# A change to a kernel

A Trainium2 kernel in raw Bass. Each change is traced through the code before it is run; then its result is given, and at the end why.

## The inputs

The reference program's inputs, by name, type and shape:

~~~text
x: float32 [1, 512, 512]
ctx_1024: float32 [1, 8192, 512]
itok_BxS_0_4095: int32 [1, 512]
itok_BxS2_1_4095: int32 [1, 8192]
L0_xattn_W_q: float32 [512, 512]
L0_xattn_b_q: float32 [512]
L0_xattn_W_kv: float32 [512, 1024]
L0_xattn_b_kv: float32 [1024]
L0_xattn_W_o: float32 [512, 512]
L0_xattn_b_o: float32 [512]
L0_attn_w_qkv: float32 [512, 1536]
L0_attn_w_o: float32 [512, 512]
L0_attn_log_scale: float32 [16]
L0_ffn_router_w: float32 [32, 512]
L0_ffn_router_bias: float32 [32]
L0_ffn_gate_w: float32 [32, 128, 512]
L0_ffn_up_w: float32 [32, 128, 512]
L0_ffn_down_w: float32 [32, 512, 128]
L0_ffn_sgate_w: float32 [512, 512]
L0_ffn_sup_w: float32 [512, 512]
L0_ffn_sdown_w: float32 [512, 512]
~~~

## The kernel

This version passes the check below. Parts that the changes do not touch are left out, as marked.

~~~python
import math
from contextlib import ExitStack
import concourse.bass as bass
from concourse import mybir
F32 = mybir.dt.float32
F32R = mybir.dt.float32r
I32 = mybir.dt.int32
ALU = mybir.AluOpType
ACT = mybir.ActivationFunctionType
AX = mybir.AxisListType.X
T = 512
D = 512
NKEY = 8192
NCH = 16
NE = 36
SCALE = 1.0 / math.sqrt(32.0)
EPS = 1e-5
MAGIC = 12582912.0
INV2PI = 0.15915494309189535
P2A = 6.28125
P2B = 0.0019350051879882812
P2C = 3.019915981956753e-07
HALF_PI = 1.5707963267948966
NEG = -1.0e30
class Engine:
    def __init__(self, e, sem):
        self.e, self.sem, self.n, self.seen = e, sem, 0, {}
    def wait(self, *marks):
        for m in marks:
            if m is None:
                continue
            if isinstance(m, list):
                self.wait(*m)
                continue
            sem, value = m
            if self.seen.get(id(sem), 0) < value:
                self.e.wait_ge(sem, value)
                self.seen[id(sem)] = value
    def sig(self, ins):
        self.n += 1
        ins.then_inc(self.sem, 1)
        return (self.sem, self.n)
    def last(self):
        return (self.sem, self.n) if self.n else None
class Lane:
    def __init__(self, sem):
        self.sem, self.n = sem, 0
    def dma(self, q, out, in_):
        out, in_ = (a.bitcast(F32) if a.dtype == F32R else a for a in (out, in_))
        q.e.dma_start(out, in_).then_inc(self.sem, 16)
        self.n += 16
        return (self.sem, self.n)
def build(nc, A, out):
    top = ExitStack()
    with top:
        def sem(name):
            return top.enter_context(nc.semaphore(name))
        PE = Engine(nc.tensor, sem("pe_done"))
        DV = Engine(nc.vector, sem("dve_done"))
        AC = Engine(nc.scalar, sem("act_done"))
        PL = Engine(nc.gpsimd, sem("pool_done"))
        SP = Engine(nc.sync, sem("sp_done"))
        lanes = []
        def lane(name):
            lanes.append(Lane(sem(name)))
            return lanes[-1]
        def stack():
            st = ExitStack()
            def sb(name, shape, dt=F32):
                return st.enter_context(nc.sbuf_tensor(name, shape, dt))
            return st, sb
        def barrier():
            marks = [x.last() for x in (PE, DV, AC, PL)] + [(l.sem, l.n) for l in lanes if l.n]
            for x in (PE, DV, AC, PL, SP):
                x.wait(marks)
        def split(src, hi, lo, ready, free=None, lo_engine=None):
            AC.wait(ready, free)
            m = AC.sig(nc.scalar.copy(hi, src))
            x = lo_engine or DV
            x.wait(ready, free, m)
            return x.sig(x.e.tensor_tensor(lo, src, hi.bitcast(F32), ALU.subtract))
        def mm3(o, lh, ll, rh, rl, nk, first=True, last=True, between=None):
            for k in range(nk):
                nc.tensor.matmul(o, lh(k), rh(k), start=first and k == 0, stop=False)
                nc.tensor.matmul(o, lh(k), rl(k), start=False, stop=False)
                ins = nc.tensor.matmul(o, ll(k), rh(k), start=False, stop=last and k == nk - 1)
                if between and k < nk - 1:
                    between()
            return ins
        kscr = nc.dram_tensor("kscr", (4, NCH, 2, 128, 512), F32, kind="Internal").ap()
        vscr = nc.dram_tensor("vscr", (NCH, 128, 4, 512), F32, kind="Internal").ap()
        cscr = nc.dram_tensor("cscr", (8, 2, 2, 16, 2, 512), F32, kind="Internal").ap()
        qscr = nc.dram_tensor("qscr", (4, 128, 4, 512), F32, kind="Internal").ap()
        wscr = nc.dram_tensor("wscr", (NE, 512), F32, kind="Internal").ap()
        PS = top.enter_context(nc.psum_tensor("PS", [128, 8, 512], F32))
        base, sbp = stack()
        ident = sbp("ident", [128, 128])
        cst = sbp("cst", [128, 48])
        ones = sbp("ones", [128, 32])
        X = sbp("X", [128, 4, 512])
# ... lines 101 to 105 left out
        l_c = lane("l_const")
        l_a = lane("l_a")
        l_b = lane("l_b")
        l_w = lane("l_w")
        t_const = l_c.dma(SP, ident[:, :], A["c_ident"])
        t_const = l_c.dma(SP, cst[:, :], A["cst"])
        t_x = l_a.dma(SP, X[:, :, :], A["x"].rearrange("o (t p) d -> p (o t) d", p=128))
# ... lines 113 to 115 left out
        def layernorm_T(src, xn, hT, lT, ready, free=None):
            DV.wait(ready)
            for t in range(4):
                m = DV.sig(nc.vector.bn_stats(st6[:, t, :], src[:, t, :]))
            DV.wait(m)
            for t in range(4):
                m = DV.sig(nc.vector.bn_aggr(mv[:, t, :], st6[:, t, :]))
            AC.wait(m, t_eps)
            m = AC.sig(nc.scalar.activation(rstd[:, :], mv[:, :, 1], ACT.Sqrt, bias=epst[:, 0:1]))
            DV.wait(m)
            m = DV.sig(nc.vector.reciprocal(rstd[:, :], rstd[:, :]))
            DV.wait(m, free)
            norm = []
            for t in range(4):
                norm.append(DV.sig(nc.vector.tensor_scalar(xn[:, t, :], src[:, t, :], mv[:, t, 0:1], rstd[:, t:t + 1],
                                                           ALU.subtract, ALU.mult)))
            return transpose_split(lambda t, c: xn[:, t, c * 128:(c + 1) * 128], hT, lT, norm, free)
        def transpose_split(blk, hT, lT, ready, free=None):
            PE.wait(ready, t_const, free)
            tr = []
            for c in range(4):
                for t in range(4):
                    ins = nc.tensor.transpose(PS[:, c, t * 128:(t + 1) * 128], blk(t, c), ident[:, :])
                tr.append(PE.sig(ins))
            done = []
            for c in range(4):
                done.append(split(PS[:, c, :], hT[:, c, :], lT[:, c, :], tr[c], free))
            return done
        cross, sbc = stack()
        mpart = sbc("mpart", [128, 16, 4, NCH])
        s1, sb1 = stack()
        qh = sb1("qh", [128, 4, 512], F32R)
        ql = sb1("ql", [128, 4, 512], F32R)
        Wh = sb1("Wh", [128, 4, 1024], F32R)
        Wl = sb1("Wl", [128, 4, 1024], F32R)
        Qbd = sb1("Qbd", [128, 16, 512], F32R)
        def write_parts(q, ln, parts, first=0):
            for i, p_ in enumerate(parts):
                m_ = ln.dma(q, qscr[first + i], p_[:, :, :])
            return m_
        def stack_rows(q, ln, dst, which):
            for i, w_ in enumerate(which):
                m_ = ln.dma(q, dst[32 * i:32 * i + 32, :, :],
                            qscr[w_].rearrange("(p h) g n -> p (h g n)", h=4))
            return m_
# ... lines 161 to 227 left out
        def swap(q, ln, dst, src):
            ln.dma(q, dst[0:64, :, :], src[64:128, :, :])
            return ln.dma(q, dst[64:128, :, :], src[0:64, :, :])
# ... lines 231 to 245 left out
        l_q = lane("l_q")
# ... lines 247 to 269 left out
        def load_y(c):
            if c < NCH:
                SP.wait(yhm.get(c - 1), ylm.get(c - 1))
                yin[c] = l_y.dma(SP, y[0][:, :, :], A["y"][c].rearrange("p (k n) -> p k n", k=4))
        def load_cs(c):
            if c < NCH:
                SP.wait(rope_done.get(c - 2))
                csm[c] = l_cs[c % 2].dma(SP, cs[c % 2][:, :, :],
                                         cscr[c // 2, c % 2].rearrange("s f t n -> (s f) (t n)")
                                         .rearrange("(p r) m -> p r m", r=1).to_broadcast([32, 4, 1024]))
        def split_y(c):
            if c >= NCH:
                return
            AC.wait(yin[c], k_use.get(c - 2))
            yhm[c] = AC.sig(nc.scalar.copy(yh[c % 2][:, :, :], y[0][:, :, :]))
            PL.wait(yin[c], k_use.get(c - 2), yhm[c])
            ylm[c] = PL.sig(nc.gpsimd.tensor_tensor(yl[c % 2][:, :, :], y[0][:, :, :], yh[c % 2][:, :, :].bitcast(F32),
                                                    ALU.subtract))
        def max_pair(c, i):
            h, qp = i // 2, i % 2
            g = h // 4
            b = pairs[0] % 3
            pairs[0] += 1
            PE.wait(khm[c, g], maxfree[b])
            for t in range(2):
                qt = 2 * qp + t
                ins = nc.tensor.matmul(PS[:, 2 * b + t, :], Qbd[:, h, qt * 128:(qt + 1) * 128], kh[c % 2][:, g, :],
                                       start=True, stop=True)
            m = PE.sig(ins)
            DV.wait(m)
            maxfree[b] = DV.sig(nc.vector.tensor_reduce(mpart[:, 4 * (h % 4) + g, 2 * qp:2 * qp + 2, c], PS[:, 2 * b:2 * b + 2, :],
                                                        AX, ALU.max))
            return m
# ... lines 303 to 307 left out
        for c in range(NCH + 1):
            todo = [(c - 1, i) for i in range(32)] if c >= 1 else []
            kev, ropes = [], []
            if c < NCH:
# ... lines 312 to 314 left out
                for u in range(8):
# ... lines 316 to 318 left out
                    H, L = yh[c % 2], yl[c % 2]
                    def between():
                        if todo:
                            max_last[c - 1] = max_pair(*todo.pop(0))
# ... lines 323 to 334 left out
                    if u < 4:
                        AC.wait(rope_done.get(c - 1))
                        m = AC.sig(nc.scalar.activation(kr[:, u, :], PS[:, 6 + b, :], ACT.Identity,
                                                        bias=cst[:, 12 + u:13 + u]))
                        kev.append(m)
                    else:
                        AC.wait(v_out.get(c - 1))
                        m = AC.sig(nc.scalar.copy(vo[0][:, u - 4, :], PS[:, 6 + b, :]))
                        vlast = m
                    bank[1][b] = m
                    if u == 3:
                        SP.wait(kev)
                        t_sw = swap(SP, l_sw, ks, kr)
                        PL.wait(kev, csm[c])
                        cosb = cs[c % 2][:, 0, :]
                        sinb = cs[c % 2][:, 1, :]
                        PL.wait(t_sw)
                        for g in range(4):
                            a = PL.sig(nc.gpsimd.tensor_tensor(kr[:, g, :], kr[:, g, :], cosb, ALU.mult))
                            b_ = PL.sig(nc.gpsimd.tensor_tensor(ks[:, g, :], ks[:, g, :], sinb, ALU.mult))
                            PL.wait(a, b_)
                            ropes.append(PL.sig(nc.gpsimd.tensor_tensor(kr[:, g, :], kr[:, g, :], ks[:, g, :], ALU.add)))
                    between()
                SP.wait(vlast)
                v_out[c] = l_vo.dma(SP, vscr[c], vo[0][:, :, :])
                AC.wait(max_last.get(c - 2), kh_out.get(c - 2))
                for g in range(4):
                    AC.wait(ropes[g])
                    khm[c, g] = AC.sig(nc.scalar.copy(kh[c % 2][:, g, :], kr[:, g, :]))
                PL.wait(khm[c, 3], kl_out.get(c - 1))
                rope_done[c] = PL.sig(nc.gpsimd.tensor_tensor(kl[:, :, :], kr[:, :, :], kh[c % 2][:, :, :].bitcast(F32),
                                                              ALU.subtract))
# ... lines 367 to 370 left out
                kh_out[c] = kl_out[c]
            else:
                for x in todo:
                    max_pair(*x)
        barrier()
        s1b.close()
        s1.close()
        R = [sbc(f"R{i}", [128, 4, 512], F32R) for i in range(4)]
        cs2 = sbc("cs2", [128, 2, 4, 512])
        s2, sb2 = stack()
        Qs = sb2("Qs", [128, 16, 512], F32R)
        nm = sb2("nm", [128, 16, 4])
        nmT = sb2("nmT", [16, 512], F32R)
        kp = [sb2(f"kp{i}", [128, 4, 512], F32R) for i in range(3)]
        vt = [sb2(f"vt{i}", [128, 4, 128]) for i in range(3)]
        P = [sb2(f"P{i}", [128, 4, 512]) for i in range(4)]
        acc = [[sb2(f"acc{g}{i}", [128, 4, 512]) for i in range(2)] for g in range(2)]
        rec = sb2("rec", [128, 512])
        on = [sb2(f"on{i}", [128, 512]) for i in range(2)]
        pr2 = sb2("pr2", [128, 512])
        tm2 = sb2("tm2", [128, 512])
        n2 = sb2("n2", [128, 512])
        ex = sb2("ex", [128, 4])
        l_k = [lane(f"l_k{i}") for i in range(3)]
        l_v = [lane(f"l_v{i}") for i in range(3)]
        t_qst = stack_rows(SP, l_q, Qs, (0, 1, 0))
        m = DV.sig(nc.vector.tensor_reduce(nm[:, :, :], mpart[:, :, :, :], AX, ALU.max, negate=True))
        PE.wait(m)
        for qt in range(4):
            ins = nc.tensor.transpose(PS[0:16, 0, qt * 128:(qt + 1) * 128], nm[:, :, qt], ident[:, :])
        m = PE.sig(ins)
        AC.wait(m)
        t_nmT = AC.sig(nc.scalar.copy(nmT[:, :], PS[0:16, 0, :]))
        for i in range(3):
            t_k1 = PL.sig(nc.gpsimd.memset(kp[i][96:97, :, :].bitcast(F32), 1.0))
        NB = 4 * NCH
        kin, vin, qk_use, pv_use = {}, {}, {}, {}
        def load_k(n):
            if n >= NB:
                return
            g, c = n // NCH, n % NCH
            i = n % 3
            SP.wait(pv_use.get(n - 3), qk_use.get(n - 3))
            kin[n] = l_k[i].dma(SP, kp[i][0:64, :, :], kscr[g, c, 0].rearrange("(r p h) n -> r p (h n)", r=1, h=4)
                                .to_broadcast([2, 32, 2048]))
            kin[n] = l_k[i].dma(SP, kp[i][64:96, :, :], kscr[g, c, 1].rearrange("(p h) n -> p (h n)", h=4))
            vin[n] = l_v[i].dma(SP, vt[i][:, :, :], vscr[c][:, :, g * 128:(g + 1) * 128])
# ... lines 418 to 423 left out
        t_ex = AC.sig(nc.scalar.activation(ex[:, :], cst[:, 4:8], ACT.Exp))
        PL.wait(t_pos, t_ex, t_k1)
        def pool(ins):
            m_ = PL.sig(ins)
            PL.wait(m_)
            return m_
        pool(nc.gpsimd.tensor_scalar(pr2[:, :], n2[:, :], cst[:, 2:3], None, ALU.mult))
# ... lines 431 to 442 left out
        O, DEN = PS[:, 6, :], PS[:, 7, :]
        ofree = dfree = None
        LAG = 2
# ... lines 446 to 449 left out
        def on_pe(kt):
            return kt % 8 == 7
        def denominators(g):
            PE.wait(accm[64 * g + 62], accm[64 * g + 61])
            for i in range(2):
                for hd in range(4):
                    ins = nc.tensor.matmul(PS[32 * hd:32 * hd + 32, 7, :], ones[:, :], acc[g % 2][i][:, hd, :],
                                           start=False, stop=i == 1)
            accfree[g % 2] = final[g] = PE.sig(ins)
        def outputs(g):
            DV.wait(final[g])
            m_ = DV.sig(nc.vector.reciprocal(rec[:, :], DEN))
            DV.wait(m_, onm[g])
            free = m_
            o = on[g % 2]
            m_ = DV.sig(nc.vector.tensor_tensor(o[:, :], o[:, :], rec[:, :], ALU.mult))
            DV.wait(m_)
            m_ = DV.sig(nc.vector.tensor_scalar(o[:, :], o[:, :], cst[:, 16 + g:17 + g], None, ALU.add))
            DV.wait(m_)
            m_ = DV.sig(nc.vector.tensor_copy(R[0][:, g, :], o[:, :]))
            DV.wait(m_)
            return free, DV.sig(nc.vector.tensor_tensor(R[1][:, g, :], o[:, :], R[0][:, g, :].bitcast(F32), ALU.subtract))
        onm, out_done = {}, {}
        for s in range(total + LAG + 4):
            if s < total:
# ... lines 475 to 479 left out
                for pr in range(2):
# ... lines 481 to 488 left out
                    if j == 3:
                        qk_use[n] = m
                    AC.wait(m, Pfree.get(s - 4), accm.get(s - 4))
                    expm[s, pr] = spfree[b] = AC.sig(nc.scalar.activation(
                        P[s % 4][:, 2 * pr:2 * pr + 2, :], PS[:, 2 * b:2 * b + 2, :], ACT.Exp, scale=SCALE))
                if not on_pe(kt):
# ... lines 495 to 498 left out
                    if nth < 2:
                        DV.wait(accfree[g % 2], t_wos if g == 1 else None)
                        accm[s] = DV.sig(nc.vector.tensor_copy(a[:, :, :], P[s % 4][:, :, :]))
                    else:
# ... lines 503 to 529 left out
            if z >= 64 and z % 64 == 2:
                dfree, t_ot = outputs(z // 64 - 1)
        barrier()
        s2.close()
        me, sbe = stack()
        W = [sbe(f"We{i}", [128, 1536]) for i in range(3)]
        V2 = sbe("V2", [128, 4, 512])
        l_e = [lane(f"l_e{i}") for i in range(3)]
        def project(extra):
            done = []
            for qt in range(4):
                PE_m = PE.sig(mm3(PS[:, qt, :], lambda k: R[0][:, k, qt * 128:(qt + 1) * 128],
                                  lambda k: R[1][:, k, qt * 128:(qt + 1) * 128],
                                  lambda k: R[2][:, k, :], lambda k: R[3][:, k, :], 4))
                DV.wait(PE_m)
                m_ = DV.sig(nc.vector.tensor_tensor(X[:, qt, :], X[:, qt, :], PS[:, qt, :], ALU.add))
                if extra is not None:
                    DV.wait(m_)
                    m_ = DV.sig(nc.vector.tensor_tensor(X[:, qt, :], X[:, qt, :], extra, ALU.add))
                done.append(m_)
            return done, PE_m
        sz, sbw = stack()
        bo = sbw("bo", [128, 512])
        xn2 = sbw("xn2", [128, 4, 512])
        qk = [sbw(f"qk{i}", [128, 4, 512]) for i in range(2)]
        w3 = [sbw(f"w3{i}", [128, 4, 512]) for i in range(3)]
        w3h = [sbw(f"w3h{i}", [128, 4, 512], F32R) for i in range(2)] + [R[2]]
        w3l = [sbw(f"w3l{i}", [128, 4, 512], F32R) for i in range(2)] + [R[3]]
        qkh = sbw("qkh", [128, 4, 512], F32R)
        qkl = sbw("qkl", [128, 4, 512], F32R)
        t = l_c.dma(SP, bo[:, :], A["b_o"].to_broadcast([128, 512]))
        DV.wait(t)
        l_w3 = [lane(f"l_w3{i}") for i in range(3)]
        t_w3 = [l_w3[p_].dma(SP, w3[p_][:, :, :], A["w_qkv"].rearrange("(k p) n -> p k n", p=128)[:, :, p_ * 512:(p_ + 1) * 512])
                for p_ in range(3)]
        for e in range(3):
            l_e[e].dma(SP, W[e][:, :], A["w_e"][e])
        t_x, t_used = project(bo[:, :])
        AC.wait(t_ang2)
        m = AC.sig(nc.scalar.activation(cs2[:, 0, :, :], cs2[:, 1, :, :], ACT.Abs))
        AC.wait(m, t_eps)
        AC.sig(nc.scalar.activation(cs2[:, 1, :, :], cs2[:, 1, :, :], ACT.Sin))
        t_sin = AC.sig(nc.scalar.activation(cs2[:, 0, :, :], cs2[:, 0, :, :], ACT.Sin, scale=-1.0, bias=hpi[:, 0:1]))
        PL.wait(t_sin)
        t_cs2 = PL.sig(nc.gpsimd.tensor_scalar(cs2[:, 1, :, :], cs2[:, 1, :, :], cst[:, 1:2], None, ALU.mult))
        t_ws = [split(w3[p_][:, :, :], w3h[p_][:, :, :], w3l[p_][:, :, :], t_w3[p_], t_used if p_ == 2 else None, PL)
                for p_ in range(3)]
        t_xT = layernorm_T(X, xn2, R[0], R[1], t_x)
        qks = None
        rot = None
        for part in range(3):
            PE.wait(t_ws[part], t_xT)
            evs = []
            for u in range(4):
                o = PS[:, 4 + u, :]
                if part:
                    PE.wait(prev[u])
                if part < 2:
                    ins = mm3(o, lambda k: w3h[part][:, k, u * 128:(u + 1) * 128],
                              lambda k: w3l[part][:, k, u * 128:(u + 1) * 128],
                              lambda k: R[0][:, k, :], lambda k: R[1][:, k, :], 4)
                else:
                    ins = mm3(o, lambda k: R[0][:, k, u * 128:(u + 1) * 128], lambda k: R[1][:, k, u * 128:(u + 1) * 128],
                              lambda k: w3h[2][:, k, :], lambda k: w3l[2][:, k, :], 4)
                AC.wait(PE.sig(ins))
                if part == 0:
                    ins = nc.scalar.mul(qk[0][:, u, :], o, SCALE)
                else:
                    ins = nc.scalar.copy((qk[1] if part == 1 else V2)[:, u, :], o)
                evs.append(AC.sig(ins))
            prev = evs
            if part < 2:
                SP.wait(evs, rot)
                x = qk[part]
                t = swap(SP, l_b, xn2, x)
                PL.wait(evs, t_cs2, t)
                a = PL.sig(nc.gpsimd.tensor_tensor(x[:, :, :], x[:, :, :], cs2[:, 0, :, :], ALU.mult))
                DV.wait(t, t_cs2)
                b = DV.sig(nc.vector.tensor_tensor(xn2[:, :, :], xn2[:, :, :], cs2[:, 1, :, :], ALU.mult))
                DV.wait(a, b)
                rot = DV.sig(nc.vector.tensor_tensor(x[:, :, :], x[:, :, :], xn2[:, :, :], ALU.add))
                m = split(x[:, :, :], qkh[:, :, :], qkl[:, :, :], rot, qks)
                SP.wait(m)
                qks = write_parts(SP, l_q, (qkh, qkl), 2 * part)
        barrier()
        sz.close()
        s4, sb4 = stack()
        QK = [sb4(f"QK{i}", [128, 16, 512], F32R) for i in range(2)]
        idr = sb4("idr", [128, 128], F32R)
        mkr = sb4("mkr", [128, 128], F32R)
        mask = sb4("mask", [128, 128])
        Pm = [sb4(f"Pm{i}", [128, 2, 512]) for i in range(2)]
        PT = [sb4(f"PT{i}", [128, 4, 128]) for i in range(4)]
        mx = sb4("mx", [128, 64])
        sm = sb4("sm", [128, 4, 16])
        ri = sb4("ri", [128, 4, 16])
        at = sb4("at", [128, 4, 512])
        wo2 = sb4("wo2", [128, 4, 512])
        l_m = lane("l_m")
        t_mask = l_m.dma(SP, mask[:, :], A["c_mask"])
        stack_rows(SP, l_q, QK[0], (0, 1, 0))
        t_st = stack_rows(SP, l_q, QK[1], (2, 2, 3))
        t_wo = l_w.dma(SP, wo2[:, :, :], A["w_o"].rearrange("(k p) n -> p k n", p=128))
        AC.sig(nc.scalar.copy(idr[:, :], ident[:, :]))
        AC.wait(t_mask)
        t_mkr = AC.sig(nc.scalar.copy(mkr[:, :], mask[:, :]))
        t_wos = split(wo2[:, :, :], R[2][:, :, :], R[3][:, :, :], t_wo, None, PL)
        PE.wait(t_st, t_mkr)
        units = [(qt, hp) for qt in range(4) for hp in range(8)]
        mk = {}
        t_at = []
        nu = len(units)
        for s in range(nu + 2):
            if s < nu:
                qt, hp = units[s]
                w = 128 * (qt + 1)
                b = 2 * (s % 2)
                PE.wait(mk.get(("e", s - 2)))
                for i in range(2):
                    h = 2 * hp + i
                    hx = 4 * (h % 4) + h // 4
                    nc.tensor.matmul(PS[:, b + i, 0:w], QK[0][0:96, hx, qt * 128:(qt + 1) * 128], QK[1][0:96, hx, 0:w],
                                     start=True, stop=False)
                    ins = nc.tensor.matmul(PS[:, b + i, w - 128:w], idr[:, :], mkr[:, :], start=False, stop=True)
                DV.wait(PE.sig(ins))
                m = DV.sig(nc.vector.tensor_reduce(mx[:, 2 * s:2 * s + 2], PS[:, b:b + 2, 0:w], AX, ALU.max, negate=True))
                AC.wait(m, mk.get(("t", s - 2)))
                for i in range(2):
                    h = 2 * hp + i
                    mk["e", s] = AC.sig(nc.scalar.activation(Pm[s % 2][:, i, 0:w], PS[:, b + i, 0:w], ACT.Exp,
                                                             bias=mx[:, 2 * s + i:2 * s + i + 1],
                                                             accum_out=sm[:, qt, h:h + 1]))
            if 1 <= s < nu + 1:
                z = s - 1
                qt, hp = units[z]
                PE.wait(mk["e", z])
                for i in range(2):
                    PE.wait(mk.get(("c", z - 1, i)))
                    for j in range(qt + 1):
                        ins = nc.tensor.transpose(PS[:, 4 + i, j * 128:(j + 1) * 128],
                                                  Pm[z % 2][:, i, j * 128:(j + 1) * 128], ident[:, :])
                    mk["t", z] = PE.sig(ins)
                    x, cp = (AC, nc.scalar.copy) if i else (DV, nc.vector.tensor_copy)
                    x.wait(mk["t", z], mk.get(("v", z - 2)))
                    mk["c", z, i] = x.sig(cp(PT[2 * (z % 2) + i][:, 0:qt + 1, :],
                                             PS[:, 4 + i, 0:128 * (qt + 1)].rearrange("p (j n) -> p j n", n=128)))
            if s >= 2:
                z = s - 2
                qt, hp = units[z]
                for i in range(2):
                    h = 2 * hp + i
                    o = PS[:, 6 + qt % 2, h * 32:(h + 1) * 32]
                    PE.wait(mk["c", z, i])
                    if h == 0 and qt >= 2:
                        PE.wait(t_at[qt - 2])
# ... lines 685 to 688 left out
                if hp == 7:
                    DV.wait(m, mk["e", z])
                    m = DV.sig(nc.vector.reciprocal(ri[:, qt, :], sm[:, qt, :]))
                    DV.wait(m)
# ... lines 693 to 697 left out
        PE.wait(t, t_wos)
        t_x, _ = project(None)
        barrier()
        s4.close()
        mo, sbm = stack()
        xh3, xl3 = R[0], R[1]
        xn3 = sbm("xn3", [128, 4, 512])
        rw = sbm("rw", [128, 4, 32])
        rwh = sbm("rwh", [128, 4, 32], F32R)
        rwl = sbm("rwl", [128, 4, 32], F32R)
        rb = sbm("rb", [128, 32])
        lg = sbm("lg", [128, 4, 32])
        sc = sbm("sc", [128, 4, 32])
        m8 = sbm("m8", [128, 4, 8])
        col = sbm("col", [128, 4, 4])
        rp = sbm("rp", [128, 4, 32])
        wT = sbm("wT", [NE, 512])
        t_rw = l_w.dma(SP, rw[:, :, :], A["router_w"].rearrange("(k p) n -> p k n", p=128))
        t_rw = l_w.dma(SP, rb[:, :], A["router_b"].to_broadcast([128, 32]))
        t_xT = layernorm_T(X, xn3, xh3, xl3, t_x)
        t_wT0 = PL.sig(nc.gpsimd.memset(wT[:, :], 1.0))
        PE.wait(split(rw[:, :, :], rwh[:, :, :], rwl[:, :, :], t_rw), t_xT)
        for t in range(4):
            ins = mm3(PS[:, 4, t * 32:(t + 1) * 32], lambda k: xh3[:, k, t * 128:(t + 1) * 128],
                      lambda k: xl3[:, k, t * 128:(t + 1) * 128], lambda k: rwh[:, k, :], lambda k: rwl[:, k, :], 4)
        m = PE.sig(ins)
        DV.wait(m)
        for t in range(4):
            m = DV.sig(nc.vector.tensor_tensor(lg[:, t, :], PS[:, 4, t * 32:(t + 1) * 32], rb[:, :], ALU.add))
        DV.wait(m)
        m = DV.sig(nc.vector.tensor_reduce(col[:, :, 0], lg[:, :, :], AX, ALU.max, negate=True))
        AC.wait(m)
        for t in range(4):
# ... lines 731 to 752 left out
        DV.wait(m)
        m = DV.sig(nc.vector.tensor_tensor(rp[:, :, :], rp[:, :, :], sc[:, :, :], ALU.mult))
        DV.wait(m)
        for t in range(4):
            m = DV.sig(nc.vector.tensor_scalar(rp[:, t, :], rp[:, t, :], col[:, t, 1:2], None, ALU.mult))
        PE.wait(m)
        for t in range(4):
            ins = nc.tensor.transpose(PS[0:32, 5, t * 128:(t + 1) * 128], rp[:, t, :], ident[:, :])
        m = PE.sig(ins)
        AC.wait(m, t_wT0)
        m = AC.sig(nc.scalar.copy(wT[0:32, :], PS[0:32, 5, :]))
        SP.wait(m)
        t_ws = l_c.dma(SP, wscr, wT[:, :])
        barrier()
        Eh = [sbm(f"Eh{i}", [128, 1536], F32R) for i in range(3)]
        El = [sbm(f"El{i}", [128, 1536], F32R) for i in range(3)]
        wb = [sbm(f"wb{i}", [128, 512]) for i in range(3)]
        sg = [sbm(f"sg{i}", [128, 512]) for i in range(2)]
        hf_ = [sbm(f"hf{i}", [128, 512]) for i in range(2)]
        hh = [sbm(f"hh{i}", [128, 512], F32R) for i in range(2)]
        hl_ = [sbm(f"hl{i}", [128, 512], F32R) for i in range(2)]
        win, es, gu, dn, hm, sgm, um = {}, {}, {}, {}, {}, {}, {}
        def load_e(e):
            if e >= NE:
                return
            SP.wait(es.get(e - 3), hm.get(e - 3))
            if e >= 3:
                l_e[e % 3].dma(SP, W[e % 3][:, :], A["w_e"][e])
            win[e] = l_e[e % 3].dma(SP, wb[e % 3][:, :], wscr[e:e + 1, :].to_broadcast([128, 512]))
        def split_e(e):
            if e < NE:
                es[e] = split(W[e % 3][:, :], Eh[e % 3][:, :], El[e % 3][:, :], win[e], dn.get(e - 3), PL)
        for e in range(3):
            load_e(e)
        split_e(0)
        for e in range(NE + 1):
            if e < NE:
                split_e(e + 1)
                H, L = Eh[e % 3], El[e % 3]
                PE.wait(es[e])
                marks = []
                for i in range(2):
                    PE.wait(um.get(e - 2))
                    ins = mm3(PS[:, 4 + 2 * (e % 2) + i, :],
                              lambda k: H[:, i * 512 + k * 128:i * 512 + (k + 1) * 128],
                              lambda k: L[:, i * 512 + k * 128:i * 512 + (k + 1) * 128],
                              lambda k: xh3[:, k, :], lambda k: xl3[:, k, :], 4)
                    marks.append(PE.sig(ins))
                G, U = PS[:, 4 + 2 * (e % 2), :], PS[:, 5 + 2 * (e % 2), :]
                AC.wait(marks[0], hm.get(e - 2))
                sgm[e] = AC.sig(nc.scalar.activation(sg[e % 2][:, :], G, ACT.Silu))
                DV.wait(sgm[e], marks[1], hm.get(e - 2))
                um[e] = m = DV.sig(nc.vector.tensor_tensor(hf_[e % 2][:, :], sg[e % 2][:, :], U, ALU.mult))
                DV.wait(m, win[e])
                m = DV.sig(nc.vector.tensor_tensor(hf_[e % 2][:, :], hf_[e % 2][:, :], wb[e % 3][:, :], ALU.mult))
                hm[e] = split(hf_[e % 2][:, :], hh[e % 2][:, :], hl_[e % 2][:, :], m, dn.get(e - 2))
                load_e(e + 3)
            if e >= 1:
                z = e - 1
                PE.wait(hm[z])
                H, L = Eh[z % 3][:, 1024:1536], El[z % 3][:, 1024:1536]
                for t in range(4):
# ... lines 815 to 817 left out
                dn[z] = PE.sig(ins)
        DV.wait(dn[NE - 1])
        for t in range(4):
            m = DV.sig(nc.vector.tensor_tensor(X[:, t, :], X[:, t, :], PS[:, t, :], ALU.add))
        SP.wait(m)
        l_out = lane("l_out")
        t_out = l_out.dma(SP, out.rearrange("o (t p) d -> p (o t) d", p=128), X[:, :, :])
        SP.wait([(l.sem, l.n) for l in lanes if l.n])
        mo.close()
        me.close()
        cross.close()
        base.close()
INV_FREQ = None
def kernel(**inputs):
# ... lines 832 to 835 left out
    I = {k: np.asarray(v) for k, v in inputs.items()}
# ... lines 837 to 879 left out
    w_e = np.empty((NE, 128, 1536), f)
    w_e[:, :, 0:512] = gate.reshape(NE, 128, 4, 128).transpose(0, 3, 2, 1).reshape(NE, 128, 512)
    w_e[:, :, 512:1024] = up.reshape(NE, 128, 4, 128).transpose(0, 3, 2, 1).reshape(NE, 128, 512)
    w_e[:, :, 1024:1536] = down
    ar["w_e"] = w_e
    nc = _bacc.Bacc("TRN2", target_bir_lowering=False, num_devices=1)
    feed, A = {}, {}
    for name, a in ar.items():
        a = np.ascontiguousarray(a)
        feed["in_" + name] = a
        A[name] = nc.dram_tensor("in_" + name, a.shape, _mybir.dt.from_np(a.dtype), kind="ExternalInput").ap()
    out = nc.dram_tensor("out_0", (1, 512, 512), _mybir.dt.float32, kind="ExternalOutput").ap()
# ... lines 892 to 895 left out
~~~

## The check

Each version is built for the chip and then run in the instruction-level simulator with its race detector on. The run must end, and the outputs must be finite and agree with the reference within bounds. A version can fail by a data race, a semaphore race, a deadlock, NaN or inf, wrong values, a read of memory that it has not written, or a refusal by the build. The simulator fills memory that was never written with NaN and refuses most reads of bytes that still belong to an earlier tile. The race detector takes semaphore waits and drains, with what follows from them, as order. Queue order serves between TensorE's matmuls and transposes, except in the row-tile case below; on another engine it does not order a compute instruction's write after an earlier compute instruction's read, whatever the distance. It also counts as data races, when nothing orders them, two engines on one PSUM bank and 32-partition quadrant, reads included; two matmuls from different row tiles of one tiling mode into one bank and quadrant; and two Pool instructions in which different Q7 cores both read or both write the same 16 partitions, the cores being counted from each operand's start partition. A wait on an engine's compute instruction covers its earlier compute instructions. Most reads of SBUF or PSUM bytes last written under another tensor's name are refused, padding included.

## Change 1, to the kernel above

~~~diff
--- before.py
+++ after.py
@@ -69,8 +69,8 @@
             def sb(name, shape, dt=F32):
                 return st.enter_context(nc.sbuf_tensor(name, shape, dt))
             return st, sb
-        def barrier():
-            marks = [x.last() for x in (PE, DV, AC, PL)] + [(l.sem, l.n) for l in lanes if l.n]
+        def barrier(but=()):
+            marks = [x.last() for x in (PE, DV, AC, PL)] + [(l.sem, l.n) for l in lanes if l.n and l not in but]
             for x in (PE, DV, AC, PL, SP):
                 x.wait(marks)
         def split(src, hi, lo, ready, free=None, lo_engine=None):
@@ -142,8 +142,9 @@
                 done.append(split(PS[:, c, :], hT[:, c, :], lT[:, c, :], tr[c], free))
             return done
         cross, sbc = stack()
-        mpart = sbc("mpart", [128, 16, 4, NCH])
+        nm = sbc("nm", [128, 16, 4])
         s1, sb1 = stack()
+        mpart = sb1("mpart", [128, 16, 4, NCH])
         qh = sb1("qh", [128, 4, 512], F32R)
         ql = sb1("ql", [128, 4, 512], F32R)
         Wh = sb1("Wh", [128, 4, 1024], F32R)
@@ -372,6 +373,8 @@
             else:
                 for x in todo:
                     max_pair(*x)
+        DV.wait(DV.last())
+        t_nm = DV.sig(nc.vector.tensor_reduce(nm[:, :, :], mpart[:, :, :, :], AX, ALU.max, negate=True))
         barrier()
         s1b.close()
         s1.close()
@@ -379,7 +382,6 @@
         cs2 = sbc("cs2", [128, 2, 4, 512])
         s2, sb2 = stack()
         Qs = sb2("Qs", [128, 16, 512], F32R)
-        nm = sb2("nm", [128, 16, 4])
         nmT = sb2("nmT", [16, 512], F32R)
         kp = [sb2(f"kp{i}", [128, 4, 512], F32R) for i in range(3)]
         vt = [sb2(f"vt{i}", [128, 4, 128]) for i in range(3)]
@@ -394,8 +396,6 @@
         l_k = [lane(f"l_k{i}") for i in range(3)]
         l_v = [lane(f"l_v{i}") for i in range(3)]
         t_qst = stack_rows(SP, l_q, Qs, (0, 1, 0))
-        m = DV.sig(nc.vector.tensor_reduce(nm[:, :, :], mpart[:, :, :, :], AX, ALU.max, negate=True))
-        PE.wait(m)
         for qt in range(4):
             ins = nc.tensor.transpose(PS[0:16, 0, qt * 128:(qt + 1) * 128], nm[:, :, qt], ident[:, :])
         m = PE.sig(ins)
@@ -533,8 +533,10 @@
         s2.close()
         me, sbe = stack()
         W = [sbe(f"We{i}", [128, 1536]) for i in range(3)]
-        V2 = sbe("V2", [128, 4, 512])
         l_e = [lane(f"l_e{i}") for i in range(3)]
+        sq, sbq = stack()
+        V2 = sbq("V2", [128, 4, 512])
+        QK = [sbq(f"QK{i}", [128, 16, 512], F32R) for i in range(2)]
         def project(extra):
             done = []
             for qt in range(4):
@@ -549,22 +551,21 @@
                 done.append(m_)
             return done, PE_m
         sz, sbw = stack()
-        bo = sbw("bo", [128, 512])
+        bo = W[0][:, 0:512]
         xn2 = sbw("xn2", [128, 4, 512])
         qk = [sbw(f"qk{i}", [128, 4, 512]) for i in range(2)]
-        w3 = [sbw(f"w3{i}", [128, 4, 512]) for i in range(3)]
+        w3 = [qk[0], qk[1], V2]
         w3h = [sbw(f"w3h{i}", [128, 4, 512], F32R) for i in range(2)] + [R[2]]
         w3l = [sbw(f"w3l{i}", [128, 4, 512], F32R) for i in range(2)] + [R[3]]
         qkh = sbw("qkh", [128, 4, 512], F32R)
         qkl = sbw("qkl", [128, 4, 512], F32R)
-        t = l_c.dma(SP, bo[:, :], A["b_o"].to_broadcast([128, 512]))
+        t = l_c.dma(SP, bo, A["b_o"].to_broadcast([128, 512]))
         DV.wait(t)
         l_w3 = [lane(f"l_w3{i}") for i in range(3)]
         t_w3 = [l_w3[p_].dma(SP, w3[p_][:, :, :], A["w_qkv"].rearrange("(k p) n -> p k n", p=128)[:, :, p_ * 512:(p_ + 1) * 512])
                 for p_ in range(3)]
-        for e in range(3):
-            l_e[e].dma(SP, W[e][:, :], A["w_e"][e])
-        t_x, t_used = project(bo[:, :])
+        t_x, t_used = project(bo)
+        SP.wait(t_x)
         AC.wait(t_ang2)
         m = AC.sig(nc.scalar.activation(cs2[:, 0, :, :], cs2[:, 1, :, :], ACT.Abs))
         AC.wait(m, t_eps)
@@ -577,6 +578,8 @@
         t_xT = layernorm_T(X, xn2, R[0], R[1], t_x)
         qks = None
         rot = None
+        stacked = []
+        l_s = [lane(f"l_s{i}") for i in range(2)]
         for part in range(3):
             PE.wait(t_ws[part], t_xT)
             evs = []
@@ -591,7 +594,7 @@
                 else:
                     ins = mm3(o, lambda k: R[0][:, k, u * 128:(u + 1) * 128], lambda k: R[1][:, k, u * 128:(u + 1) * 128],
                               lambda k: w3h[2][:, k, :], lambda k: w3l[2][:, k, :], 4)
-                AC.wait(PE.sig(ins))
+                AC.wait(PE.sig(ins), t_ws[part])
                 if part == 0:
                     ins = nc.scalar.mul(qk[0][:, u, :], o, SCALE)
                 else:
@@ -611,14 +614,18 @@
                 m = split(x[:, :, :], qkh[:, :, :], qkl[:, :, :], rot, qks)
                 SP.wait(m)
                 qks = write_parts(SP, l_q, (qkh, qkl), 2 * part)
-        barrier()
+                SP.wait(qks)
+                t_st = stack_rows(SP, l_s[part], QK[part], (0, 1, 0) if part == 0 else (2, 2, 3))
+                stacked.append(t_st)
+        for e in range(3):
+            l_e[e].dma(SP, W[e][:, :], A["w_e"][e])
+        barrier(l_e)
         sz.close()
         s4, sb4 = stack()
-        QK = [sb4(f"QK{i}", [128, 16, 512], F32R) for i in range(2)]
         idr = sb4("idr", [128, 128], F32R)
         mkr = sb4("mkr", [128, 128], F32R)
         mask = sb4("mask", [128, 128])
-        Pm = [sb4(f"Pm{i}", [128, 2, 512]) for i in range(2)]
+        Pm = [sb4(f"Pm{i}", [128, 2, 512]) for i in range(3)]
         PT = [sb4(f"PT{i}", [128, 4, 128]) for i in range(4)]
         mx = sb4("mx", [128, 64])
         sm = sb4("sm", [128, 4, 16])
@@ -627,19 +634,17 @@
         wo2 = sb4("wo2", [128, 4, 512])
         l_m = lane("l_m")
         t_mask = l_m.dma(SP, mask[:, :], A["c_mask"])
-        stack_rows(SP, l_q, QK[0], (0, 1, 0))
-        t_st = stack_rows(SP, l_q, QK[1], (2, 2, 3))
         t_wo = l_w.dma(SP, wo2[:, :, :], A["w_o"].rearrange("(k p) n -> p k n", p=128))
         AC.sig(nc.scalar.copy(idr[:, :], ident[:, :]))
         AC.wait(t_mask)
         t_mkr = AC.sig(nc.scalar.copy(mkr[:, :], mask[:, :]))
         t_wos = split(wo2[:, :, :], R[2][:, :, :], R[3][:, :, :], t_wo, None, PL)
-        PE.wait(t_st, t_mkr)
+        PE.wait(stacked, t_mkr)
         units = [(qt, hp) for qt in range(4) for hp in range(8)]
         mk = {}
         t_at = []
         nu = len(units)
-        for s in range(nu + 2):
+        for s in range(nu + 3):
             if s < nu:
                 qt, hp = units[s]
                 w = 128 * (qt + 1)
@@ -653,28 +658,28 @@
                     ins = nc.tensor.matmul(PS[:, b + i, w - 128:w], idr[:, :], mkr[:, :], start=False, stop=True)
                 DV.wait(PE.sig(ins))
                 m = DV.sig(nc.vector.tensor_reduce(mx[:, 2 * s:2 * s + 2], PS[:, b:b + 2, 0:w], AX, ALU.max, negate=True))
-                AC.wait(m, mk.get(("t", s - 2)))
+                AC.wait(m, mk.get(("t", s - 3)))
                 for i in range(2):
                     h = 2 * hp + i
-                    mk["e", s] = AC.sig(nc.scalar.activation(Pm[s % 2][:, i, 0:w], PS[:, b + i, 0:w], ACT.Exp,
+                    mk["e", s] = AC.sig(nc.scalar.activation(Pm[s % 3][:, i, 0:w], PS[:, b + i, 0:w], ACT.Exp,
                                                              bias=mx[:, 2 * s + i:2 * s + i + 1],
                                                              accum_out=sm[:, qt, h:h + 1]))
-            if 1 <= s < nu + 1:
-                z = s - 1
+            if 2 <= s < nu + 2:
+                z = s - 2
                 qt, hp = units[z]
                 PE.wait(mk["e", z])
                 for i in range(2):
                     PE.wait(mk.get(("c", z - 1, i)))
                     for j in range(qt + 1):
                         ins = nc.tensor.transpose(PS[:, 4 + i, j * 128:(j + 1) * 128],
-                                                  Pm[z % 2][:, i, j * 128:(j + 1) * 128], ident[:, :])
+                                                  Pm[z % 3][:, i, j * 128:(j + 1) * 128], ident[:, :])
                     mk["t", z] = PE.sig(ins)
                     x, cp = (AC, nc.scalar.copy) if i else (DV, nc.vector.tensor_copy)
                     x.wait(mk["t", z], mk.get(("v", z - 2)))
                     mk["c", z, i] = x.sig(cp(PT[2 * (z % 2) + i][:, 0:qt + 1, :],
                                              PS[:, 4 + i, 0:128 * (qt + 1)].rearrange("p (j n) -> p j n", n=128)))
-            if s >= 2:
-                z = s - 2
+            if s >= 3:
+                z = s - 3
                 qt, hp = units[z]
                 for i in range(2):
                     h = 2 * hp + i
@@ -699,6 +704,7 @@
         t_x, _ = project(None)
         barrier()
         s4.close()
+        sq.close()
         mo, sbm = stack()
         xh3, xl3 = R[0], R[1]
         xn3 = sbm("xn3", [128, 4, 512])
@@ -712,58 +718,6 @@
         col = sbm("col", [128, 4, 4])
         rp = sbm("rp", [128, 4, 32])
         wT = sbm("wT", [NE, 512])
-        t_rw = l_w.dma(SP, rw[:, :, :], A["router_w"].rearrange("(k p) n -> p k n", p=128))
-        t_rw = l_w.dma(SP, rb[:, :], A["router_b"].to_broadcast([128, 32]))
-        t_xT = layernorm_T(X, xn3, xh3, xl3, t_x)
-        t_wT0 = PL.sig(nc.gpsimd.memset(wT[:, :], 1.0))
-        PE.wait(split(rw[:, :, :], rwh[:, :, :], rwl[:, :, :], t_rw), t_xT)
-        for t in range(4):
-            ins = mm3(PS[:, 4, t * 32:(t + 1) * 32], lambda k: xh3[:, k, t * 128:(t + 1) * 128],
-                      lambda k: xl3[:, k, t * 128:(t + 1) * 128], lambda k: rwh[:, k, :], lambda k: rwl[:, k, :], 4)
-        m = PE.sig(ins)
-        DV.wait(m)
-        for t in range(4):
-            m = DV.sig(nc.vector.tensor_tensor(lg[:, t, :], PS[:, 4, t * 32:(t + 1) * 32], rb[:, :], ALU.add))
-        DV.wait(m)
-        m = DV.sig(nc.vector.tensor_reduce(col[:, :, 0], lg[:, :, :], AX, ALU.max, negate=True))
-        AC.wait(m)
-        for t in range(4):
-            m = AC.sig(nc.scalar.activation(sc[:, t, :], lg[:, t, :], ACT.Exp, bias=col[:, t, 0:1],
-                                            accum_out=col[:, t, 1:2]))
-        DV.wait(m)
-        m = DV.sig(nc.vector.reciprocal(col[:, :, 2], col[:, :, 1]))
-        DV.wait(m)
-        for t in range(4):
-            m = DV.sig(nc.vector.tensor_scalar(sc[:, t, :], sc[:, t, :], col[:, t, 2:3], None, ALU.mult))
-        DV.wait(m)
-        for t in range(4):
-            m = DV.sig(nc.vector.max(m8[:, t, :], sc[:, t, :]))
-        DV.wait(m)
-        m = DV.sig(nc.vector.tensor_reduce(col[:, :, 3], m8[:, :, 0:4], AX, ALU.add))
-        DV.wait(m)
-        m = DV.sig(nc.vector.tensor_scalar(col[:, :, 3], col[:, :, 3], 1e-12, None, ALU.max))
-        DV.wait(m)
-        m = DV.sig(nc.vector.reciprocal(col[:, :, 1], col[:, :, 3]))
-        m = DV.sig(nc.vector.memset(m8[:, :, 4:8], -1.0))
-        DV.wait(m)
-        for t in range(4):
-            m = DV.sig(nc.vector.match_replace(rp[:, t, :], m8[:, t, :], sc[:, t, :], -2.0))
-        DV.wait(m)
-        m = DV.sig(nc.vector.tensor_scalar(rp[:, :, :], rp[:, :, :], -2.0, None, ALU.is_equal))
-        DV.wait(m)
-        m = DV.sig(nc.vector.tensor_tensor(rp[:, :, :], rp[:, :, :], sc[:, :, :], ALU.mult))
-        DV.wait(m)
-        for t in range(4):
-            m = DV.sig(nc.vector.tensor_scalar(rp[:, t, :], rp[:, t, :], col[:, t, 1:2], None, ALU.mult))
-        PE.wait(m)
-        for t in range(4):
-            ins = nc.tensor.transpose(PS[0:32, 5, t * 128:(t + 1) * 128], rp[:, t, :], ident[:, :])
-        m = PE.sig(ins)
-        AC.wait(m, t_wT0)
-        m = AC.sig(nc.scalar.copy(wT[0:32, :], PS[0:32, 5, :]))
-        SP.wait(m)
-        t_ws = l_c.dma(SP, wscr, wT[:, :])
-        barrier()
         Eh = [sbm(f"Eh{i}", [128, 1536], F32R) for i in range(3)]
         El = [sbm(f"El{i}", [128, 1536], F32R) for i in range(3)]
         wb = [sbm(f"wb{i}", [128, 512]) for i in range(3)]
@@ -771,23 +725,89 @@
         hf_ = [sbm(f"hf{i}", [128, 512]) for i in range(2)]
         hh = [sbm(f"hh{i}", [128, 512], F32R) for i in range(2)]
         hl_ = [sbm(f"hl{i}", [128, 512], F32R) for i in range(2)]
-        win, es, gu, dn, hm, sgm, um = {}, {}, {}, {}, {}, {}, {}
+        l_wb = [lane(f"l_wb{i}") for i in range(3)]
+        win, wbin, es, dn, hm, sgm, um = {}, {}, {}, {}, {}, {}, {}
         def load_e(e):
             if e >= NE:
                 return
-            SP.wait(es.get(e - 3), hm.get(e - 3))
-            if e >= 3:
-                l_e[e % 3].dma(SP, W[e % 3][:, :], A["w_e"][e])
-            win[e] = l_e[e % 3].dma(SP, wb[e % 3][:, :], wscr[e:e + 1, :].to_broadcast([128, 512]))
+            SP.wait(es.get(e - 3))
+            win[e] = l_e[e % 3].dma(SP, W[e % 3][:, :], A["w_e"][e])
+        def load_wb(e):
+            if e >= NE:
+                return
+            SP.wait(hm.get(e - 3))
+            wbin[e] = l_wb[e % 3].dma(SP, wb[e % 3][:, :], wscr[e:e + 1, :].to_broadcast([128, 512]))
         def split_e(e):
             if e < NE:
                 es[e] = split(W[e % 3][:, :], Eh[e % 3][:, :], El[e % 3][:, :], win[e], dn.get(e - 3), PL)
+        t_rw = l_w.dma(SP, rw[:, :, :], A["router_w"].rearrange("(k p) n -> p k n", p=128))
+        t_rw = l_w.dma(SP, rb[:, :], A["router_b"].to_broadcast([128, 32]))
         for e in range(3):
-            load_e(e)
+            win[e] = (l_e[e].sem, l_e[e].n)
         split_e(0)
+        split_e(1)
+        t_xT = layernorm_T(X, xn3, xh3, xl3, t_x)
+        t_wT0 = PL.sig(nc.gpsimd.memset(wT[:, :], 1.0))
+        PE.wait(split(rw[:, :, :], rwh[:, :, :], rwl[:, :, :], t_rw), t_xT)
+        for t in range(4):
+            ins = mm3(PS[:, 0, t * 32:(t + 1) * 32], lambda k: xh3[:, k, t * 128:(t + 1) * 128],
+                      lambda k: xl3[:, k, t * 128:(t + 1) * 128], lambda k: rwh[:, k, :], lambda k: rwl[:, k, :], 4)
+        m = PE.sig(ins)
+        DV.wait(m)
+        for t in range(4):
+            m = DV.sig(nc.vector.tensor_tensor(lg[:, t, :], PS[:, 0, t * 32:(t + 1) * 32], rb[:, :], ALU.add))
+        DV.wait(m)
+        m = DV.sig(nc.vector.tensor_reduce(col[:, :, 0], lg[:, :, :], AX, ALU.max, negate=True))
+        AC.wait(m)
+        for t in range(4):
+            m = AC.sig(nc.scalar.activation(sc[:, t, :], lg[:, t, :], ACT.Exp, bias=col[:, t, 0:1],
+                                            accum_out=col[:, t, 1:2]))
+        DV.wait(m)
+        m = DV.sig(nc.vector.reciprocal(col[:, :, 2], col[:, :, 1]))
+        DV.wait(m)
+        for t in range(4):
+            m = DV.sig(nc.vector.tensor_scalar(sc[:, t, :], sc[:, t, :], col[:, t, 2:3], None, ALU.mult))
+        DV.wait(m)
+        for t in range(4):
+            m = DV.sig(nc.vector.max(m8[:, t, :], sc[:, t, :]))
+        DV.wait(m)
+        m = DV.sig(nc.vector.tensor_reduce(col[:, :, 3], m8[:, :, 0:4], AX, ALU.add))
+        DV.wait(m)
+        m = DV.sig(nc.vector.tensor_scalar(col[:, :, 3], col[:, :, 3], 1e-12, None, ALU.max))
+        DV.wait(m)
+        m = DV.sig(nc.vector.reciprocal(col[:, :, 1], col[:, :, 3]))
+        m = DV.sig(nc.vector.memset(m8[:, :, 4:8], -1.0))
+        DV.wait(m)
+        for t in range(4):
+            m = DV.sig(nc.vector.match_replace(rp[:, t, :], m8[:, t, :], sc[:, t, :], -2.0))
+        DV.wait(m)
+        m = DV.sig(nc.vector.tensor_scalar(rp[:, :, :], rp[:, :, :], -2.0, None, ALU.is_equal))
+        DV.wait(m)
+        m = DV.sig(nc.vector.tensor_tensor(rp[:, :, :], rp[:, :, :], sc[:, :, :], ALU.mult))
+        DV.wait(m)
+        for t in range(4):
+            m = DV.sig(nc.vector.tensor_scalar(rp[:, t, :], rp[:, t, :], col[:, t, 1:2], None, ALU.mult))
+        t_rp = m
+        def weights_out():
+            PE.wait(t_rp)
+            for t in range(4):
+                ins = nc.tensor.transpose(PS[0:32, 1, t * 128:(t + 1) * 128], rp[:, t, :], ident[:, :])
+            m = PE.sig(ins)
+            AC.wait(m, t_wT0)
+            m = AC.sig(nc.scalar.copy(wT[0:32, :], PS[0:32, 1, :]))
+            SP.wait(m)
+            t_ws = l_c.dma(SP, wscr, wT[:, :])
+            return t_ws
+        PE.wait(t_xT)
+        def weigh(e):
+            x = hf_[e % 2][:, :]
+            DV.wait(um[e], wbin[e])
+            m_ = DV.sig(nc.vector.tensor_tensor(x, x, wb[e % 3][:, :], ALU.mult))
+            hm[e] = split(x, hh[e % 2][:, :], hl_[e % 2][:, :], m_, dn.get(e - 2))
         for e in range(NE + 1):
             if e < NE:
-                split_e(e + 1)
+                if e >= 1:
+                    split_e(e + 1)
                 H, L = Eh[e % 3], El[e % 3]
                 PE.wait(es[e])
                 marks = []
@@ -798,15 +818,19 @@
                               lambda k: L[:, i * 512 + k * 128:i * 512 + (k + 1) * 128],
                               lambda k: xh3[:, k, :], lambda k: xl3[:, k, :], 4)
                     marks.append(PE.sig(ins))
+                if e == 0:
+                    SP.wait(weights_out())
+                    for q in range(3):
+                        load_wb(q)
                 G, U = PS[:, 4 + 2 * (e % 2), :], PS[:, 5 + 2 * (e % 2), :]
                 AC.wait(marks[0], hm.get(e - 2))
                 sgm[e] = AC.sig(nc.scalar.activation(sg[e % 2][:, :], G, ACT.Silu))
                 DV.wait(sgm[e], marks[1], hm.get(e - 2))
-                um[e] = m = DV.sig(nc.vector.tensor_tensor(hf_[e % 2][:, :], sg[e % 2][:, :], U, ALU.mult))
-                DV.wait(m, win[e])
-                m = DV.sig(nc.vector.tensor_tensor(hf_[e % 2][:, :], hf_[e % 2][:, :], wb[e % 3][:, :], ALU.mult))
-                hm[e] = split(hf_[e % 2][:, :], hh[e % 2][:, :], hl_[e % 2][:, :], m, dn.get(e - 2))
+                um[e] = DV.sig(nc.vector.tensor_tensor(hf_[e % 2][:, :], sg[e % 2][:, :], U, ALU.mult))
+                weigh(e)
                 load_e(e + 3)
+                if e >= 1:
+                    load_wb(e + 2)
             if e >= 1:
                 z = e - 1
                 PE.wait(hm[z])
@@ -882,7 +906,7 @@
     w_e[:, :, 512:1024] = up.reshape(NE, 128, 4, 128).transpose(0, 3, 2, 1).reshape(NE, 128, 512)
     w_e[:, :, 1024:1536] = down
     ar["w_e"] = w_e
-    nc = _bacc.Bacc("TRN2", target_bir_lowering=False, num_devices=1)
+    nc = _bacc.Bacc("TRN2", target_bir_lowering=False, num_devices=1, dynamic_dma_scratch_size=1024)
     feed, A = {}, {}
     for name, a in ar.items():
         a = np.ascontiguousarray(a)
~~~

### Trace

**Step 1. Hunks.**
- `barrier(but=())`: leaves named lanes out.
- `nm` goes to `cross`, `mpart` to `s1`. The reduce into `nm` moves before the barrier, and `PE.wait(m)` goes.
- `V2` and `QK` go to a new stack `sq`. `bo` becomes `W[0][:, 0:512]`, and `w3` becomes `[qk[0], qk[1], V2]`.
- The `w_e` loads move after the part loop, and `SP.wait(t_x)` is added.
- The part loop gains the `t_ws[part]` wait and stacks into `QK[part]` on lanes `l_s`.
- Attention: `Pm` has 3 slots, transposes lag by 2, PV lags by 3, and there are nu+3 trips.
- Router: it uses banks 0 and 1, its barrier is gone, and `weights_out` runs inside e=0. `wb` gets lanes `l_wb`, plus `weigh` and `load_wb`.
- `dynamic_dma_scratch_size=1024`.

**Step 2. `nm` and `mpart`.** `DV.wait(DV.last())` precedes the reduce, so every `maxfree` write of `mpart` is complete. `barrier()` takes `x.last()` after `t_nm`, so PE has waited for `nm` before its transposes. It also precedes `s1.close()`, so `mpart` is read before its bytes are reused. `nm` is written under its own name in `cross`, outside the closed stacks. Closed.

**Step 3. Space in the projection phase, bytes per partition.**
- Base: 512+192+128+8192 = 9024, plus the small statistics tiles.
- Cross: 256+32768+16384 = 49408.
- `W`: 18432. `V2`: 8192. `QK`: 65536.
- `sz`: `xn2` 8192, `qk` 16384, `w3h` 16384, `w3l` 16384, `qkh`+`qkl` 16384, in all 73728.

The sum is 224320. The partition has 229376; less 1024 of scratch leaves 228352, a margin of 4032. Lines 101 to 105 are left out. The statistics tiles used later (`st6`, `mv`, `rstd`, `epst`, `hpi`) come to a few hundred bytes, so it fits if the scratch argument counts bytes per partition. The old 16 KiB carveout left about 208 KiB, so the argument is needed. The printed DMAs all issue from SP. The Trainium skill's DMA page ties the SBUF descriptor ring to GpSimd DMAs, and none is printed. `s1` gains only 256 bytes while the limit rises.

**Step 4. `bo` in `W[0]`.** The DMA on `l_c` writes it, `DV.wait(t)` guards it, and `project` reads it on DV. Could the later `w_e[0]` load overtake that read? `SP.wait(t_x)` holds all four final adds, and the load comes later on SP. It is ordered.

**Step 5. `w3` aliases.** `split` reads `qk[0]` on AC and then on PL; `t_ws[0]` is the PL mark, issued after PL waited for AC. The evacuation into `qk[0]` follows `AC.wait(PE.sig(ins), t_ws[part])`. The same line protects `qk[1]` at part 1 and `V2` at part 2. Does that wait close a cycle? The PL splits need only earlier AC copies, `t_sin` and loads. No cycle.

**Step 6. Stacking.** At part 0, `write_parts` fills qscr[0], [1]; `SP.wait(qks)` takes the full count of `l_q`, then three DMAs read them into rows 0-95 of `QK[0]`. Part 1 writes qscr[2], [3] and stacks (2,2,3). The DRAM slots are disjoint from the part 0 reads. The DMA page says only the full increment proves landing, and every wait here is on a lane's running total. Attention reads rows `0:96` only. `barrier(l_e)` still includes `l_s`, and `PE.wait(stacked, t_mkr)` accepts the list.

**Step 7. Loads in flight over `sz.close()`.** `W` lives in `me`, which stays open until the end, so these DMAs touch no freed bytes. The plain barrier after the second `project` waits for `l_e` at 16.

**Step 8. Attention pipeline.** `Pm`: at s=3, slot 0 waits `("t",0)`, set at s=2. At s=31, slot 1 waits `("t",28)`, set at s=30.
- Score banks: s=2 reuses banks 0, 1 after `("e",0)`; that wait is unchanged.
- Banks 4, 5: z=1 at s=3 waits `("c",0,i)`.
- `PT`: the copy of z=2 at s=4 waits `("v",0)`, which PV z=0 produced at s=3. PV z=1 at s=4 reads the other pair.
- Drain: s=33 transposes z=31, and s=34 runs its PV.

PE order is scores(s), transposes(s-2), PV(s-3). AC order is exp(s), copy(s-2), and exp(s) needs `("t",s-3)`, already ahead on PE. There is no cycle. At `hp == 7`, `mk["e", z]` covers every `sm[:, qt]` write; later exps write the next `qt`. Lines 685-688 and 693-697 are left out, including the PV mark and the output write; the diff does not alter them.

**Step 9. Router without its barrier.** `win[e]` for e<3 is (sem, 16). `layernorm_T` writes banks 0-3; `t_xT` holds the DV marks, each after AC's read, before logits enter bank 0. `t_rp` orders the transposes to bank 1 after the `rp` writes. Is either bank still being read when the down product of expert 0 starts? `PE.wait(hm[0])` is a DV mark later than the `lg` reads, and it waited on an AC copy issued after the `wT` copy. A wait on an engine's compute instruction covers its earlier compute instructions, so both reads are covered. Gate/up of e=0 uses banks 4, 5, idle since the barrier.

**Step 10. `wscr` and `wb`.** `wT` is memset on PL and `AC.wait(m, t_wT0)` precedes the copy. `SP.wait(weights_out())` takes full DMA completion before `load_wb(0..2)`. At e=1, `load_wb(3)` waits `hm[0]`, after DV's read of `wb[0]`; e=33 loads 35. `weigh(3)` finds `wbin[3]` from e=1.

**Step 11. Expert weights.** Splits 0 and 1 are early; e=1 splits 2, e=2 splits 3. `load_e(3)` at e=0 waits `es[0]`, a PL mark after AC's read, and gives value 32. `split_e(3)` waits `dn[0]`, set at e=1; e=35 calls `split_e(36)`, which does nothing. `hf_` and `sg` reuse waits `hm[e-2]`, and `hh` waits `dn[e-2]`. At e=0, SP waits only for work already queued on PE and AC, and DV waits for `wb` after that, so there is no circle. `rb` is covered because DV waited `t_rw` in the `rw` split.

**Step 12. Forecast.** No fault was found. The riskiest new access is the reuse of banks 0 and 1 by the down products without a barrier, closed by `PE.wait(hm[z])`. The remaining doubt is the 4032-byte space margin and the meaning of the scratch argument. A pass is expected.

Verdict before the run: it passes the check (chance of passing: 84 in 100).

### Result

The version passed the check.

## Why change 1 passed

A near version failed with a data race:

~~~text
RaceCondition: Single-core race (core 0)
READ(mpart) without proper synchronization with prior op WRITE(mpart) which is DVE instruction #567, but this READ is only synchronized with DVE instructions through #566.
Prior Instruction I-5793 : DVE TensorReduce wait:S[pe_done]>=646 out=[dt.float32@mpart_set+751:[[1024, 128], [16, 2]]] in=[dt.float32@PS_set+2048:[[4096, 128], [512, 2], [1, 512]]] op=AluOpType.max axis=AxisListType.X  update:S[dve_done]++1
Current Instruction I-5804 : DVE TensorReduce out=[dt.float32@nm_set:[[64, 128], [1, 64]]] in=[dt.float32@mpart_set:[[1024, 128], [16, 64], [1, 16]]] op=AluOpType.max axis=AxisListType.X negate=True  update:S[dve_done]++1
~~~

From that version to this one:

~~~diff
--- before.py
+++ after.py
@@ -374,4 +374,5 @@
                 for x in todo:
                     max_pair(*x)
+        DV.wait(DV.last())
         t_nm = DV.sig(nc.vector.tensor_reduce(nm[:, :, :], mpart[:, :, :, :], AX, ALU.max, negate=True))
         barrier()
~~~

The easiest place to break was the reduce into `nm`, moved ahead of `barrier()`. In the earlier kernel it stood after that call, and `x.wait(marks)` made DV wait for its own `DV.last()`. Moved up, it loses that wait. The one line that differs, `DV.wait(DV.last())`, restores it.

The near version lacks the line. The message names the `mpart` write #567 as unsynchronized, with order only through #566. Its output offset 751 is 11·64 + 2·16 + 15: `c` = 15, `g` = 3, `h` = 14, `qp` = 1, so pair `i` = 29 in PS bank 4. The bound fits the code. The last pair, `i` = 31, waits on PE for `maxfree[b]` of `i` = 28, which shares its banks. DV's wait for that matmul therefore covers DVE work through `i` = 28, but not the last three writes.

The rule is the stated check: queue order on DVE does not order a read after a write. The Trainium skill's VectorE page also says DRAIN does not make a same-engine read-after-write safe. It reports that one intervening DVE op removed the measured stale read. The last write (offsets 1007 and 1023) directly precedes the reduce but is read at its end, so harm on a chip is unclear and not run.

The trace in hindsight. Step 2 decided it: it quoted `DV.wait(DV.last())` and tied it to every `mpart` write, the very line that the near version lacks. Step 12 ranked another access, banks 0 and 1, as riskiest.

Step 3 is false in "`s1` gains only 256 bytes": `mpart` moves in with 16·4·16·4 = 4096 bytes; 256 is the growth of the phase total, from `nm`. Its sum of 224320 and margin of 4032 recount correctly. Two lists of waits are too short, without harm. Step 5 says that the PL splits need only AC copies, `t_sin` and loads, but the third also waits for `t_used`, a PE mark of the earlier `project`. Step 11 says that SP at e=0 waits only for work on PE and AC, but `load_e(3)` there waits for `es[0]`, a PL mark already queued.

The pass settles the space doubt and that the build accepts the scratch argument. Step 3 estimated the left-out statistics tiles. Step 8 rested partly on the left-out PV lines, and step 9 on the left-out down-product lines, whose banks only the final adds imply.

To carry over. When a DVE read is moved ahead of a barrier, check whether that barrier held DVE's wait on its own earlier writes, and count how far the remaining waits through PE reach.
